# A change to a kernel

A Trainium2 kernel in raw Bass. Each change is traced through the code before it is run; then its result is given, and at the end why.

## The inputs

The reference program's inputs, by name, type and shape:

~~~text
L0_attn_x: float32 [4, 256, 256]
L0_attn_Wq: float32 [128, 256]
L0_attn_Wk: float32 [128, 256]
L0_attn_Wv: float32 [256, 256]
L0_attn_Wog: float32 [256, 256]
L0_attn_Wig: float32 [8, 256]
L0_attn_big: float32 [8]
L0_attn_Wfg: float32 [8, 256]
L0_attn_bfg: float32 [8]
L0_attn_gamma: float32 [8, 32]
L0_attn_Wout: float32 [256, 256]
L0_ffn_router_w: float32 [16, 256]
L0_ffn_expert_bias: float32 [16]
L0_ffn_gate_proj: float32 [16, 256, 224]
L0_ffn_up_proj: float32 [16, 256, 224]
L0_ffn_down_proj: float32 [16, 224, 256]
L1_attn_Wq: float32 [128, 256]
L1_attn_Wk: float32 [128, 256]
L1_attn_Wkg1: float32 [16, 256]
L1_attn_Wkg2: float32 [128, 16]
L1_attn_bkg2: float32 [128]
L1_attn_Wv: float32 [256, 256]
L1_attn_Wg: float32 [256, 256]
L1_attn_bg: float32 [256]
L1_attn_Wo: float32 [256, 256]
L1_ffn_gate_weight: float32 [32, 256]
L1_ffn_gate_up_proj: float32 [32, 192, 256]
L1_ffn_down_proj: float32 [32, 256, 96]
L1_ffn_layer_alpha: float32 []
~~~

## The kernel

This version passes the check below. Parts that the changes do not touch are left out, as marked.

~~~python
import itertools
from contextlib import ExitStack
import concourse.bass as bass
from concourse import mybir
ALU = mybir.AluOpType
ACT = mybir.ActivationFunctionType
F32 = mybir.dt.float32
# ... lines 8 to 16 stand in the diff
    NT = T // P
    KD = D // P
    TB = S // P
# ... lines 20 to 30 left out
    EPS_LN = 1e-5
    TAU = 0.05
    E0, I0 = a["gateup0"].shape[0], a["gateup0"].shape[2] // 2
    PAIR, QUAD = 2, 4
    E1, I1 = a["gateup1"].shape[0] * QUAD, a["gateup1"].shape[2] // 2 // QUAD
    V0, O0, Q0, K0, IG0, FG0 = 0, D, 2 * D, 2 * D + P, 2 * D + 2 * P, 2 * D + 2 * P + 32
# ... lines 37 to 39 left out
    with ExitStack() as ctx:
        def sb(name, shape, dt=F32):
            return ctx.enter_context(nc.sbuf_tensor(name, shape, dt))
        def sem(name):
            return ctx.enter_context(nc.semaphore(name))
# ... lines 45 to 50 stand in the diff
        zb = sb("zb", [P, BANK], BF16)
        head_masks = sb("head_masks", [P, 4])
        gate_b = sb("gate_b", [P, 2])
# ... lines 54 to 58 left out
        bg = sb("bg", [1, D])
        wkg2 = sb("wkg2", [16, P])
        iota_e = sb("iota_e", [P, E1])
        first8 = sb("first8", [P, 8])
        sums = sb("sums", [P, E0 + E1 + NH1])
        wr_sum = sums[:, 0:E0 + E1]
        head_sum = sums[:, E0 + E1:E0 + E1 + NH1]
# ... lines 66 to 71 stand in the diff
        XL = sb("XL", [P, KD, T], F32R)
        HTH, HTL = XH, XL
        OGATE = sb("OGATE", [P, NT, D])
# ... lines 75 to 78 left out
        FA_WORDS = KD * T + KD * W0C + VXC + DV0 + 2 * T + KD * D + 2 * BANK
        SQ = sb("SQ", [P, 4, D])
        FA = sb("FA", [P, FA_WORDS])
        at = 0
        def take(n):
            nonlocal at
            at += n
            return FA[:, at - n:at]
# ... lines 87 to 95 left out
        DEC = take(T)
        KT = take(T)
        STATE = take(2 * T).rearrange("p (s t) -> p s t", s=2)
# ... lines 99 to 104 stand in the diff
        W0H = RA[:, 0:KD * W0C].rearrange("p (k n) -> p k n", k=KD)
        W0L = RA[:, KD * W0C:2 * KD * W0C].rearrange("p (k n) -> p k n", k=KD)
        VTH = RA[:, 0:KD * T].rearrange("p (k t) -> p k t", k=KD)
        VTL = RA[:, KD * T:2 * KD * T].rearrange("p (k t) -> p k t", k=KD)
# ... lines 109 to 116 left out
        WRT = sb("WRT", [P, KD, E0 + E1])
        WRC = E0 + E1
# ... lines 119 to 124 stand in the diff
        NMH = sb("NMH", [P, S], F32R)
        NML = sb("NML", [P, S])
        NMD = sb("NMD", [P, 3 * P], F32R)
        BGH, BGL = NMH[0:1, 0:D], NMD[0:1, 0:D]
        ATF = sb("ATF", [P, 2, TB, P])
        EW = sb("EW", [P, 2, 3 * P])
        WW = sb("WW", [P, 3, 3 * P])
        st = sb("st", [P, NT, 6])
        mv = sb("mv", [P, NT, 2])
        rstd = sb("rstd", [P, NT])
        rv = sb("rv", [P, NT])
        nb = sb("nb", [P, NT])
# ... lines 137 to 143 left out
        EQ = sb("EQ", [P, NT, E1])
        rsum = sb("rsum", [P, NT])
# ... lines 146 to 151 stand in the diff
        t3 = sb("t3", [P, NT, 8])
        CW = sb("CW", [P, NT, E1])
        MG = KD * 2 * I0
        MD = 2 * D
        EG = sb("EG", [P, 2, MG])
        ED = sb("ED", [P, 2, MD])
        EGH = sb("EGH", [P, 2, MG], F32R)
        EGL = sb("EGL", [P, 2, MG], F32R)
        EDH = sb("EDH", [P, 2, MD], F32R)
        EDL = sb("EDL", [P, 2, MD], F32R)
        round_mark = sb("round_mark", [P, 3])
        SIL = sb("SIL", [P, 2, 256])
        WEIGHTS = [WW[:, 0, :], WW[:, 1, :], WW[:, 2, :], SIL[:].rearrange("p a c -> p (a c)")[:, 0:3 * P]]
        MI = 3 * P
        HH = SQ[:].rearrange("p a d -> p (a d)")[:, 0:2 * MI].rearrange("p (s c) -> p s c", s=2)
        EHH = sb("EHH", [P, 2, MI], F32R)
        EHL = sb("EHL", [P, 2, MI], F32R)
        ld_const = sem("ld_const")
# ... lines 170 to 177 left out
        ld_exp = [sem("ld_exp0"), sem("ld_exp1")]
# ... lines 179 to 183 left out
        w0v_hi = sem("w0v_hi")
        x0_split = sem("x0_split")
        pool_chain = sem("pool_chain")
        v_centred = sem("v_centred")
# ... lines 188 to 197 left out
        w_split = sem("w_split")
# ... lines 199 to 222 left out
        tp_done = sem("tp_done")
        hi_done = sem("hi_done")
        lo_done = sem("lo_done")
        y_done = sem("y_done")
        ln_var = sem("ln_var")
        ln_rstd = sem("ln_rstd")
        ln_bias = sem("ln_bias")
        x_dve = sem("x_dve")
        x_act = sem("x_act")
# ... lines 232 to 236 left out
        exp_split = sem("exp_split")
# ... lines 238 to 243 left out
        dn_done = sem("dn_done")
# ... lines 245 to 258 left out
        s_done = sem("s_done")
        qs_done = sem("qs_done")
# ... lines 261 to 266 stand in the diff
            def link(self, ins):
                ins.then_inc(self.s, 1)
                self.n += 1
                self.eng.wait_ge(self.s, self.n)
            def mark(self, ins):
                ins.then_inc(self.s, 1)
                self.n += 1
                return self.n
            def need(self, n):
                self.eng.wait_ge(self.s, n)
# ... lines 277 to 281 left out
        def wait_x(eng, n, t):
            eng.wait_ge(x_act if t // 2 % 2 else x_dve, n * (NT // 2) + 2 * (t // 4) + t % 2 + 1)
        class Moe:
# ... lines 285 to 297 left out
            def buffers(self, par):
                flat = lambda x: x[:].rearrange("p a c -> p (a c)")
                if self.parts == 1:
                    g = [x[:, par, 0:self.gcols] for x in (EG, EGH, EGL)]
                    d = [x[0:self.IP, par, 0:self.dcols] for x in (ED, EDH, EDL)]
                elif par == 0:
                    g = [flat(x)[:, 0:self.gcols] for x in (EG, EGH, EGL)]
                    d = [flat(x)[:, 0:self.dcols] for x in (ED, EDH, EDL)]
                else:
                    n = self.gcols
                    g = [FA[:, 0:n], RA[:, 0:n], RA[:, n:2 * n]]
                    d = [FA[:, GLA_WORDS:GLA_WORDS + self.dcols], RA[:, 2 * n:2 * n + self.dcols],
# ... lines 310 to 317 stand in the diff
        def run_units(eng, m, now, later, between=None):
            base = UB[m.n]
            def step(pos, u, have_past):
                for j in range(max(m.parts, len(later))):
# ... lines 322 to 333 left out
            with eng.Fori(1, m.total // m.body) as i:
                for pos in range(m.body):
                    step(pos, i * m.body + (base + pos), True)
            for pos in range(max(lag for _, lag in later)):
# ... lines 338 to 343 stand in the diff
        HEADS_AT, SQUARE_AT, SUMS_AT = (4, 5), (5, 6), (6, 7)
        HEAD_ORDER = (0, 3, 1, 2, 4, 7, 5, 6)
        block = ctx.enter_context(nc.Block())
        @block.sync
        def _(sp):
            sp.dma_start(XT, a["xT"].rearrange("(k p) t -> p k t", p=P)).then_inc(ld_xt, 16)
            sp.dma_start(W0T, a["w0T"].rearrange("(k p) n -> p k n", p=P)).then_inc(ld_w0, 16)
            consts = [(ident[:], a["ident"]), (identb[:], a["identb"]), (futb[:], a["futb"]),
# ... lines 352 to 358 stand in the diff
            sp.dma_start(WRT[:], a["wrT"].rearrange("(k p) n -> p k n", p=P)).then_inc(ld_wr, 16)
# ... lines 360 to 365 stand in the diff
                gate_up, src = (a["gateup0"], a["down0"]) if m.n == 0 else (a["gateup1"], a["down1"])
                land_g, _, _, land_d, _, _ = m.buffers(par)
                sp.dma_start(land_g.rearrange("p (k c) -> p k c", k=KD),
                             gate_up[bass.ds(e, 1)].rearrange("o (k p) i -> p (o k) i", p=P)
                             ).then_inc(ld_exp[par], 16)
                sp.dma_start(land_d.rearrange("p (c d) -> p c d", d=D),
                             src[bass.ds(e, 1)].rearrange("o (c p) d -> p (o c) d", p=m.IP)
                             ).then_inc(ld_exp[par], 16)
# ... lines 374 to 386 left out
        def _(pool):
# ... lines 388 to 390 left out
            def split(hi, lo, src):
                ch.link(pool.tensor_scalar(hi, src, 1.0, 0.0, ALU.mult, ALU.add))
                return pool.tensor_tensor(lo, src, hi.bitcast(F32), ALU.subtract)
            pool.wait_ge(ld_w0, 16)
            pool.tensor_scalar(W0H[:, :, Q0:Q0 + 2 * P], W0T[:, :, Q0:Q0 + 2 * P], 1.0, 0.0, ALU.mult, ALU.add
                               ).then_inc(w0_hi, 1)
# ... lines 397 to 403 stand in the diff
            split(WO0H[:], WO0L[:], WO0T).then_inc(w_split, 1)
            pool.wait_ge(ld_wr, 16)
            split(WRS[:, :, 0:WRC], WRS[:, :, WRC:2 * WRC], WRT[:]).then_inc(w_split, 1)
            pool.wait_ge(v_centred, 2)
            split(W1H[:], W1L[:], W1T).then_inc(w_split, 1)
            pool.wait_ge(ld_wo1, 16)
            split(WO1H[:], WO1L[:], WO1T).then_inc(w_split, 1)
# ... lines 411 to 413 left out
            def split_expert(m, par, loaded, free_at, ordinal):
                pool.wait_ge(ld_exp[par], loaded)
                if free_at is not None:
                    pool.wait_ge(dn_done, free_at)
                pool.tensor_tensor(round_mark[:, 0:1], round_mark[:, 1:2], round_mark[:, 2:3], ALU.add)
                g, gh, gl, d, dh, dl = m.buffers(par)
                pool.tensor_scalar(gh, g, 1.0, 0.0, ALU.mult, ALU.add).then_inc(pool_chain, 1)
                pool.tensor_scalar(dh, d, 1.0, 0.0, ALU.mult, ALU.add).then_inc(pool_chain, 1)
                pool.wait_ge(pool_chain, ordinal * 2 + (chained + 2))
                pool.tensor_tensor(gl, g, gh.bitcast(F32), ALU.subtract)
                pool.tensor_tensor(dl, d, dh.bitcast(F32), ALU.subtract
                                   ).then_inc(exp_split, 1)
            split(BGH, BGL, bg[:]).then_inc(w_split, 1)
            chained = ch.n
            loads = 16 * 2
# ... lines 429 to 440 stand in the diff
                if v >= 2:
                    pool.wait_ge(qs_used, v - 1)
                c = slice(BANK if v == DV1 - 1 else 0, T)
                pool.tensor_tensor(QS[:, v % 2, c], STATE[:, v % 2, c], QT[:, c], ALU.mult).then_inc(qs_done, 1)
# ... lines 445 to 450 left out
        def _(act):
            ch = Counter(act, act_chain)
            warmed = itertools.count()
            def warm(func):
                c = next(warmed)
                act.activation(act_scratch[:, c:c + 1], ident[:, 0:1], func)
# ... lines 457 to 483 left out
            for u in range((B + 1) * NH0):
                b, h = u // NH0, u % NH0
                if b < B:
# ... lines 487 to 491 left out
                    act.activation(EW[:, u % 2, S:S + P], bank(u % 2)[:, S:S + P], ACT.Exp,
                                   bias=ATF[:, 0, 1, c:c + 1]).then_inc(e_ready, 1)
# ... lines 494 to 500 left out
            def head_rstd(n, nh):
                warm(ACT.Sqrt)
                act.wait_ge(var_ready, n + 1)
                act.activation(hr[:, :, 0:nh], hr[:, :, 0:nh], ACT.Sqrt).then_inc(rstd_ready, 1)
            def hi_parts(n, dst):
                for p in range(NT // 2):
                    act.wait_ge(tp_done, n * (NT // 2) + p + 1)
                    act.activation(dst[:, :, p * 2 * P:(p + 1) * 2 * P].rearrange("p k (t c) -> p t k c", t=2),
# ... lines 509 to 517 stand in the diff
                                       bias=nb[:, t:t + 1], scale=rstd[:, t:t + 1]).then_inc(x_act, 1)
                warm(ACT.Exp)
            def evacuate_logits(n):
                act.wait_ge(rt_mm, 3 * n + 1)
                act.activation(LT[:, 0:BANK], bank(0)[0:2 * WRC, :], ACT.Copy).then_inc(lt_read, 1)
# ... lines 523 to 526 left out
            def moe_act(m):
                IP, I = m.IP, m.I
                def silu(pos, u, j):
                    s, q = (pos * m.parts + j) % 2, m.part(u, j)
                    act.wait_ge(gu_done, q + 1)
                    wait_past(act, h_ready, q - 1)
                    act.activation(SIL[:, s, 0:I], bank(s)[:, 0:I], ACT.Silu).then_inc(sil_done, 1)
                def hi(pos, u):
                    s = pos % 2
                    act.wait_ge(ht_done, u + 1)
# ... lines 537 to 551 stand in the diff
            def value_hi(k, b0):
                for hf in range(2):
                    act.wait_ge(vt_mm, 2 * k + hf + 1)
                    act.activation(VTH[:, k, hf * BANK:(hf + 1) * BANK], bank(b0 + hf), ACT.Copy).then_inc(vt_hi, 1)
# ... lines 556 to 590 left out
            moe_act(MOES[1])
            layernorm(3, XA)
        @block.vector
# ... lines 594 to 599 stand in the diff
            def weights_lo(c0, cn):
                dve.tensor_tensor(W0L[:, :, c0:c0 + cn], W0T[:, :, c0:c0 + cn],
                                  W0H[:, :, c0:c0 + cn].bitcast(F32), ALU.subtract).then_inc(x0_split, 1)
            dve.wait_ge(w0_hi, 1)
            weights_lo(Q0, 2 * P)
            def centre_values(view, nh):
                acc = hn[:, 0:KD, 0:nh]
                for k in range(KD):
                    ins = dve.tensor_reduce(hn[:, k, 0:nh], view(k), AX_X, ALU.add)
                ch.link(ins)
                ch.link(dve.tensor_scalar(acc, acc, -1.0 / (D // nh), None, ALU.mult))
                for k in range(KD):
# ... lines 612 to 618 stand in the diff
            dve.wait_ge(w0_hi, 2)
            weights_lo(O0, D)
# ... lines 621 to 696 left out
            def lo_parts(n, dst, hi):
                for p in range(NT // 2):
                    dve.wait_ge(hi_done, n * (NT // 2) + p + 1)
                    ap = lambda x: x[:, :, p * 2 * P:(p + 1) * 2 * P].rearrange("p k (t c) -> p t k c", t=2)
                    for t in range(2):
                        ins = dve.tensor_tensor(ap(dst)[:, t], bank(p).rearrange("p (t k c) -> p t k c", t=2, k=KD)[:, t],
                                                ap(hi).bitcast(F32)[:, t], ALU.subtract)
                    ins.then_inc(lo_done, 1)
            def layernorm(n, dst, y, count):
                for p in range(NT // 2):
                    dve.wait_ge(y, count(p))
                    for t in (2 * p, 2 * p + 1):
                        stats = ch.mark(dve.bn_stats(st[:, t, :], bank(4 + p)[:, (t % 2) * D:(t % 2 + 1) * D]))
                ch.need(stats)
                for t in range(NT):
                    ins = dve.bn_aggr(mv[:, t, :], st[:, t, :])
# ... lines 713 to 719 stand in the diff
                    if t // 2 % 2 == 0:
                        dve.tensor_scalar(dst[:, t, :], bank(4 + t // 2)[:, (t % 2) * D:(t % 2 + 1) * D],
                                          mv[:, t, 0:1], rstd[:, t:t + 1], ALU.subtract, ALU.mult).then_inc(x_dve, 1)
# ... lines 723 to 768 left out
            def combine(m, i):
# ... lines 770 to 781 left out
                if i % 3 == 0:
                    ins = dve.tensor_tensor(eq, iota_e[:, e0:e1].unsqueeze(1).unsqueeze(3).broadcast_to(shape),
                                            each(tif[:]), ALU.is_equal)
                elif i % 3 == 1:
                    ins = dve.tensor_tensor(eq, eq, each(t2[:]), ALU.mult)
# ... lines 787 to 790 left out
            def moe_dve(m):
                I, IP = m.I, m.IP
                W = I // m.pair
                def gate_up(pos, u, part):
# ... lines 795 to 799 left out
                    for j in range(m.pair):
# ... lines 801 to 807 left out
                        ins = dve.scalar_tensor_tensor(
# ... lines 809 to 811 left out
                def lo(pos, u):
                    s = pos % 2
                    dve.wait_ge(hhi_done, u + 1)
                    c = slice(0, m.IC * P)
                    dve.tensor_tensor(EHL[0:IP, s, c], bank(2 + s)[0:IP, c], EHH[0:IP, s, c].bitcast(F32),
# ... lines 817 to 836 stand in the diff
                                  ALU.add).then_inc(g_read, 1)
            halves = [slice(hf * BANK, (hf + 1) * BANK) for hf in range(2)]
# ... lines 839 to 883 left out
            for p in range(NT // 2):
                dve.wait_ge(o_mm, p + 1)
                o = bank(p).rearrange("p (t v h) -> p t h v", t=2, v=DV1)
                for t in range(2):
                    ins = dve.tensor_tensor(OGATE[:, 2 * p + t, :].rearrange("p (h v) -> p h v", h=NH1), o[:, t],
# ... lines 889 to 904 left out
        def _(pe):
            def mm3(o, lhs, rhs, start, stop):
                n = 3 * len(lhs)
                i = 0
                for (lh, ll), (rh, rl) in zip(lhs, rhs):
                    for l, r in ((lh, rh), (lh, rl), (ll, rh)):
                        ins = pe.matmul(o, l, r, start=start and i == 0, stop=stop and i == n - 1,
                                        skip_group_check=True)
                        i += 1
                return ins
            def xs(t):
                return [(XH[:, k, t * P:(t + 1) * P], XL[:, k, t * P:(t + 1) * P]) for k in range(KD)]
            def xm(hf):
                return [(XH[:, k, hf * BANK:(hf + 1) * BANK], XL[:, k, hf * BANK:(hf + 1) * BANK]) for k in range(KD)]
            def ws(wh, wl, c, n):
                return [(wh[:, k, c:c + n], wl[:, k, c:c + n]) for k in range(KD)]
# ... lines 921 to 934 left out
            for g, c in ((2, Q0), (4, K0)):
                for hf in range(2):
                    mm3(bank(g + hf), ws(W0H, W0L, c, P), xm(hf), True, True).then_inc(qk_mm, 1)
            pe.wait_ge(x0_split, 3)
            for t in range(NT):
                if t >= 2:
                    pe.wait_ge(vo_done, t - 1)
                mm3(bank(6 + t % 2), xs(t), ws(W0H, W0L, 0, 2 * D), True, True).then_inc(vo_mm, 1)
            def gates_to_tokens(src, dst):
# ... lines 944 to 950 stand in the diff
            def decays(u):
                r = bank(u % 2)
# ... lines 953 to 958 left out
                pe.matmul(own, identb[:], futb[:].unsqueeze(1).broadcast_to([P, 2, P]), start=False, stop=True,
                          skip_group_check=True).then_inc(r_ready, 1)
            def scores(p):
# ... lines 962 to 964 left out
                for tt, c0 in enumerate((0, S)):
                    for u in (2 * p, 2 * p + 1):
                        h = HEAD_ORDER[u % NH0]
                        rows = slice(32 * (h // 2), 32 * (h // 2) + 32)
# ... lines 969 to 1052 left out
            def moe_pe(m):
# ... lines 1054 to 1057 left out
                def gate_up(pos, u, j):
                    s, par = (pos * m.parts + j) % 2, pos // m.units
                    if pos % m.units == 0 and j == 0:
                        first = (u - (base + pos)) // m.units if not isinstance(u, int) else 0
                        pe.wait_ge(exp_split, first + (EB[m.n] + par + 1))
                    wait_past(pe, h_ready, m.part(u, j) - 1)
                    wh, wl = [x.rearrange("p (k c) -> p k c", k=KD)[:, :, j * 2 * I:(j + 1) * 2 * I]
                              for x in m.buffers(par)[1:3]]
                    ins = mm3(bank(s)[:, 0:2 * I], xs(pos % m.units), ws(wh, wl, 0, 2 * I), True, True)
                    ins.then_inc(gu_done, 1)
                def turn(pos, u):
                    s = pos % 2
                    pe.wait_ge(h_ready, m.part(u, m.parts - 1) + 1)
                    wait_past(pe, hlo_done, u - 1)
                    for j in range(IC):
                        ins = pe.transpose(bank(2 + s)[0:IP, j * P:(j + 1) * P], HH[:, s, j * IP:(j + 1) * IP], ident[:])
                    ins.then_inc(ht_done, 1)
                def down(pos, u):
                    s, par = pos % 2, pos // m.units
                    pe.wait_ge(hlo_done, u + 1)
                    t = pos % m.units
                    lhs = [(EHH[0:IP, s, c * P:(c + 1) * P], EHL[0:IP, s, c * P:(c + 1) * P]) for c in range(IC)]
                    dh, dl = m.buffers(par)[4:6]
                    rhs = [(dh[:, c * D:(c + 1) * D], dl[:, c * D:(c + 1) * D]) for c in range(IC)]
                    ins = mm3(bank(4 + t // 2)[:, (t % 2) * D:(t % 2 + 1) * D], lhs, rhs, False, True)
# ... lines 1083 to 1088 stand in the diff
            transposes(0, HC, lambda t: pe.wait_ge(gated, t + 1))
            pe.wait_ge(w_split, 1)
            project(0, WO0H, WO0L)
# ... lines 1092 to 1098 stand in the diff
                for hf in range(2):
                    if after is not None:
                        pe.wait_ge(*after(hf))
                    mm3(bank(b0 + hf), ws(W1H, W1L, c, P), xm(hf), True, True).then_inc(done, 1)
            feature_major(4, Z1, g_mm, lambda hf: (lo_done, 2 * (NT // 2) + 2 * (hf + 1)))
            for hf in range(2):
                mm3(bank(hf), ws(W1H, W1L, V1, P), xm(hf), True, True).then_inc(vt_mm, 1)
# ... lines 1106 to 1197 left out
def kernel(**inputs):
# ... lines 1199 to 1202 left out
    B, S, D = g["L0_attn_x"].shape
    P = 128
# ... lines 1205 to 1208 left out
    rows = np.arange(P)
# ... lines 1210 to 1223 left out
    bf = ml_dtypes.bfloat16
    futb = np.where(rows[:, None] > rows[None, :], -1e30, 0.0).astype(bf)
    block2 = np.zeros((P, 2, 2 * NH1), f32)
    for i in range(2):
        block2[rows, i, i * NH1 + rows // DK1] = 1
    sums = np.concatenate([np.tile(np.eye(48, dtype=f32), (3, 1))[0:P],
                           np.tile(np.eye(NH1, dtype=f32), (P // NH1, 1))], 1)
# ... lines 1231 to 1233 left out
    arrays = {
# ... lines 1235 to 1239 left out
        "w1T": np.concatenate([wv1, g["L1_attn_Wg"], g["L1_attn_Wq"], g["L1_attn_Wk"],
                               np.tile(g["L1_attn_Wkg1"], (8, 1))]).T,
        "wo1T": g["L1_attn_Wo"].T,
        "wrT": np.concatenate([g["L0_ffn_router_w"], g["L1_ffn_gate_weight"]]).T,
        "gate_b": np.stack([np.tile(g["L0_attn_big"], P // NH0), np.tile(g["L0_attn_bfg"], P // NH0)], 1),
# ... lines 1245 to 1259 left out
        "rep1": rep1,
        "iota_e": rowsof(np.arange(32, dtype=f32)),
# ... lines 1262 to 1267 stand in the diff
    for name, v in arrays.items():
        v = np.ascontiguousarray(v)
# ... lines 1270 to 1275 left out
~~~

## The check

Each version is built for the chip and then run in the instruction-level simulator with its race detector on. The run must end, and the outputs must be finite and agree with the reference within bounds. A version can fail by a data race, a semaphore race, a deadlock, NaN or inf, wrong values, a read of memory that it has not written, or a refusal by the build. The simulator fills memory that was never written with NaN and refuses most reads of bytes that still belong to an earlier tile.

## Change 1, to the kernel above

~~~diff
--- before.py
+++ after.py
@@ -8,9 +8,11 @@
 F32R = mybir.dt.float32r
 BF16 = mybir.dt.bfloat16
 U32 = mybir.dt.uint32
+I32 = mybir.dt.int32
 AX_X = mybir.AxisListType.X
 P = 128
 BANK = 512
+NCONST = 18
 def build_kernel(nc, a, out):
     B, S, D = a["x"].shape
     T = B * S
@@ -45,6 +47,11 @@
         PS = ctx.enter_context(nc.psum_tensor("PS", [P, 8, BANK], F32))
         def bank(n):
             return PS[:, n, :]
+        TOP0 = 4
+        SLOT_TILES = (T * TOP0 - E0) // P + E0
+        TABLE = 48
+        xg = nc.dram_tensor("xg", (SLOT_TILES * P, D), F32).ap()
+        yg = nc.dram_tensor("yg", (SLOT_TILES * P, D), F32).ap()
         ident = sb("ident", [P, P])
         identb = sb("identb", [P, P], BF16)
         futb = sb("futb", [P, P], BF16)
@@ -66,6 +73,12 @@
         block2 = sb("block2", [P, 2, 2 * NH1])
         sel0 = sb("sel0", [P, B * NH0], F32R)
         rep1 = sb("rep1", [P, 8, P], F32R)
+        earlier = sb("earlier", [P, P], BF16)
+        tile_no = sb("tile_no", [1, TABLE])
+        signs = sb("signs", [1, E0])
+        chosen, onesb = zb[:, 0:NT * E0], zb[:, NT * E0:NT * E0 + P]
+        tile_needs, tile_par, tiles_to = [bg[:, c:c + n].bitcast(I32)
+                                          for c, n in ((0, TABLE), (TABLE, TABLE), (2 * TABLE, E0))]
         XA = sb("XA", [P, NT, D])
         XB = sb("XB", [P, NT, D])
         XH = sb("XH", [P, KD, T], F32R)
@@ -99,6 +112,13 @@
         QS = take(2 * T).rearrange("p (s t) -> p s t", s=2)
         OT = take(KD * T).rearrange("p (k t) -> p k t", k=KD)
         GLA_WORDS = at
+        picks = FA[:, 0:NT * E0 * TOP0].rearrange("p (t e k) -> p t e k", t=NT, e=E0)
+        picks2 = FA[:, NT * E0 * TOP0:2 * NT * E0 * TOP0].rearrange("p (t e k) -> p t e k", t=NT, e=E0)
+        passed = FA[0:1, 1024:1024 + TABLE * E0].rearrange("p (i e) -> p i e", i=TABLE)
+        tile_no_f = FA[0:1, 1024 + TABLE * E0:1024 + TABLE * E0 + TABLE]
+        XG = FA[:, 2048:3072].rearrange("p (s d) -> p s d", s=4)
+        YO = FA[:, 3072:4096].rearrange("p (s d) -> p s d", s=4)
+        GT = FA[:, 4096:4096 + 20 * D].rearrange("p (s d) -> p s d", s=20)
         OSQ = [SQ[:].rearrange("p a d -> p (a d)"), QS[:, 0, :]]
         KG, KGL = OT[:, 0, :], OT[:, 1, :]
         RA = sb("RA", [P, max(2 * KD * W0C, 2 * KD * T)], F32R)
@@ -119,6 +139,8 @@
         WRS = sb("WRS", [P, KD, 2 * WRC], F32R)
         GI = sb("GI", [P, S])
         GF = sb("GF", [P, S])
+        slots_f = GI[:, 0:NT * TOP0]
+        etiles, elast, efirst = [GI[:, NT * TOP0 + n * E0:NT * TOP0 + (n + 1) * E0] for n in range(3)]
         NL = sb("NL", [P, S])
         AS = sb("AS", [P, S])
         MX = sb("MX", [P, S])
@@ -146,6 +168,7 @@
         rbest = sb("rbest", [P, NT])
         top = sb("top", [P, NT, 8])
         tix = sb("tix", [P, NT, 8], U32)
+        slots = tix[:].rearrange("p t k -> p (t k)")[:, 0:NT * TOP0]
         tif = sb("tif", [P, NT, 8])
         t1 = sb("t1", [P, NT, 8])
         t2 = sb("t2", [P, NT, 8])
@@ -261,6 +284,29 @@
         qs_last = sem("qs_last")
         o_mm = sem("o_mm")
         qs_used = sem("qs_used")
+        zero_set = sem("zero_set")
+        xg_zero = sem("xg_zero")
+        mask_ready = sem("mask_ready")
+        rank_mm = sem("rank_mm")
+        slots_ready = sem("slots_ready")
+        tables_ready = sem("tables_ready")
+        scattered = sem("scattered")
+        xg_ld = [sem(f"xg_ld{i}") for i in range(4)]
+        yg_st = [sem(f"yg_st{i}") for i in range(4)]
+        back_ld = [sem(f"back_ld{i}") for i in range(5)]
+        gu_split = sem("gu_split")
+        sx_tp = sem("sx_tp")
+        sx_hi = sem("sx_hi")
+        sx_lo = sem("sx_lo")
+        sgu_done = sem("sgu_done")
+        ssil_done = sem("ssil_done")
+        sh_ready = sem("sh_ready")
+        sht_done = sem("sht_done")
+        shh_done = sem("shh_done")
+        shl_done = sem("shl_done")
+        tiles_done = sem("tiles_done")
+        y_evac = sem("y_evac")
+        back_used = sem("back_used")
         class Counter:
             def __init__(self, eng, s):
                 self.eng, self.s, self.n = eng, s, 0
@@ -310,8 +356,8 @@
                          flat(W1H)[:, 0:self.dcols]]
                 return g + d
         MOES = [Moe(0, E0, I0, 1, 1, 2, 4), Moe(1, E1, I1, PAIR, QUAD // PAIR, 3, 8)]
-        UB = [0, MOES[0].total, MOES[0].total + MOES[1].total]
-        UP = [0, MOES[0].total * MOES[0].parts]
+        UB = [0, 0, MOES[1].total]
+        UP = [0, 0]
         EB = [0, MOES[0].E, MOES[0].E + MOES[1].E]
         xd = a["x"].rearrange("b (n p) d -> p (b n) d", p=P)
         outd = out.rearrange("b (n p) d -> p (b n) d", p=P)
@@ -338,6 +384,7 @@
                 for fn, lag in later:
                     if pos < lag:
                         fn((pos - lag) % m.body, base + m.total + pos - lag)
+        LN_BASE = (0, 1, 1 + NT // 2, 2 + NT // 2)
         SQUARES_AT = 12
         LATE_VALUES_AT = 1
         FLOOR_AT, EVAC_AT, TOKENS_AT = 2, 1, 4
@@ -352,7 +399,8 @@
                       (head_masks[:], a["head_masks"]), (gate_b[:], a["gate_b"]), (gamma[:], a["gamma"]),
                       (bias_r0[:], a["bias_r0"]), (alpha[:], a["alpha"]), (bkg[:], a["bkg"]), (bg[:], a["bg"]),
                       (wkg2[:], a["wkg2T"]), (iota_e[:], a["iota_e"]), (first8[:], a["first8"]),
-                      (block2[:], a["block2"]), (sums[:], a["sums"])]
+                      (block2[:], a["block2"]), (sums[:], a["sums"]), (earlier[:], a["earlier"]),
+                      (tile_no[:], a["tile_no"]), (signs[:], a["signs"])]
             for dst, src in consts:
                 sp.dma_start(dst, src).then_inc(ld_const, 16)
             sp.dma_start(WO0T, a["wo0T"].rearrange("(k p) n -> p k n", p=P)).then_inc(ld_wo0, 16)
@@ -360,6 +408,10 @@
             sp.dma_start(W1T, a["w1T"].rearrange("(k p) n -> p k n", p=P)).then_inc(ld_w1, 16)
             sp.dma_start(WO1T, a["wo1T"].rearrange("(k p) n -> p k n", p=P)).then_inc(ld_wo1, 16)
             sp.dma_start(XA[:], xd).then_inc(ld_x, 16)
+            sp.wait_ge(zero_set, 1)
+            sp.dma_start(xg.rearrange("(n p) d -> p n d", p=P),
+                         EQ[:].rearrange("p t e -> p (t e)").unsqueeze(1).broadcast_to([P, SLOT_TILES, D])
+                         ).then_inc(xg_zero, 16)
             def load_expert(m, e, par, free_at):
                 if free_at is not None:
                     sp.wait_ge(exp_split, free_at)
@@ -397,7 +449,7 @@
             pool.tensor_scalar(W0H[:, :, O0:O0 + D], W0T[:, :, O0:O0 + D], 1.0, 0.0, ALU.mult, ALU.add
                                ).then_inc(w0_hi, 1)
             ch.link(pool.memset(round_mark[:], 0.0))
-            pool.wait_ge(ld_const, 16 * 15)
+            pool.wait_ge(ld_const, 16 * NCONST)
             pool.wait_ge(ld_wo0, 16)
             for k in range(KD):
                 ch.link(pool.tensor_scalar(WO0T[:, k, :], WO0T[:, k, :], gamma[:, k:k + 1], 0.0, ALU.mult, ALU.add))
@@ -429,12 +481,45 @@
             m = MOES[0]
             for e in range(2):
                 split_expert(m, e % 2, loads, None, e)
-            with pool.Fori(1, m.E // 2) as i:
-                for par in range(2):
-                    split_expert(m, par, i * loads + loads, i * m.body + (par + 1) * m.units - m.body, i * 2 + par)
+            pool.tensor_tensor(round_mark[:, 0:1], round_mark[:, 1:2], round_mark[:, 2:3], ALU.add).then_inc(gu_split, 2)
+            pool.wait_ge(xg_zero, 16)
+            pool.wait_ge(slots_ready, 1)
+            for t in range(NT):
+                wait_x(pool, 0, t)
+                for k in range(TOP0):
+                    n = t * TOP0 + k
+                    pool.indirect_dma_start(
+                        out=xg, out_offset=bass.IndirectOffsetOnAxis(ap=slots[:, n:n + 1], axis=0),
+                        in_=XB[:, t, :], in_offset=None).then_inc(scattered, 16)
+            pool.wait_ge(tables_ready, 1)
+            for e in range(2, m.E):
+                free_at = pool.value_load(tiles_to[0:1, e - 2:e - 1], min_val=1, max_val=SLOT_TILES)
+                g, gh, gl, d, dh, dl = m.buffers(e % 2)
+                pool.wait_ge(ld_exp[e % 2], loads * (e // 2 + 1))
+                pool.wait_ge(sgu_done, free_at)
+                pool.tensor_tensor(round_mark[:, 0:1], round_mark[:, 1:2], round_mark[:, 2:3], ALU.add)
+                pool.tensor_scalar(gh, g, 1.0, 0.0, ALU.mult, ALU.add).then_inc(pool_chain, 1)
+                pool.wait_ge(pool_chain, chained + 2 * e + 1)
+                pool.tensor_tensor(gl, g, gh.bitcast(F32), ALU.subtract).then_inc(gu_split, 1)
+                pool.wait_ge(tiles_done, free_at)
+                pool.tensor_tensor(round_mark[:, 0:1], round_mark[:, 1:2], round_mark[:, 2:3], ALU.add)
+                pool.tensor_scalar(dh, d, 1.0, 0.0, ALU.mult, ALU.add).then_inc(pool_chain, 1)
+                pool.wait_ge(pool_chain, chained + 2 * e + 2)
+                pool.tensor_tensor(dl, d, dh.bitcast(F32), ALU.subtract).then_inc(exp_split, 1)
+            for r in range(4):
+                pool.wait_ge(yg_st[r], 16 * len(range(r, SLOT_TILES, 4)))
+            for t in range(NT):
+                if t >= 5:
+                    pool.wait_ge(back_used, t - 4)
+                for k in range(TOP0):
+                    n = t * TOP0 + k
+                    pool.indirect_dma_start(
+                        out=GT[:, n % 20, :], out_offset=None, in_=yg,
+                        in_offset=bass.IndirectOffsetOnAxis(ap=slots[:, n:n + 1], axis=0)).then_inc(back_ld[t % 5], 16)
             m = MOES[1]
             had = loads * (EB[1] // 2)
-            split_expert(m, 0, had + loads, UB[1], EB[1])
+            pool.wait_ge(tiles_done, SLOT_TILES)
+            split_expert(m, 0, had + loads, None, EB[1])
             pool.wait_ge(q_ready, 4)
             for v in range(DV1):
                 pool.wait_ge(s_done, v + 1)
@@ -509,9 +594,9 @@
                                    bank(p).rearrange("p (t k c) -> p t k c", t=2, k=KD), ACT.Copy).then_inc(hi_done, 1)
             def layernorm(n, dst):
                 warm(ACT.Sqrt)
-                act.wait_ge(ln_var, n + 1)
+                act.wait_ge(ln_var, LN_BASE[n] + 1)
                 act.activation(rstd[:], rv[:], ACT.Sqrt).then_inc(ln_rstd, 1)
-                act.wait_ge(ln_bias, n + 1)
+                act.wait_ge(ln_bias, LN_BASE[n] + 1)
                 for t in range(NT):
                     if t // 2 % 2:
                         act.activation(dst[:, t, :], bank(4 + t // 2)[:, (t % 2) * D:(t % 2 + 1) * D], ACT.Identity,
@@ -537,15 +622,72 @@
                     wait_past(act, dn_done, u - 1)
                     act.activation(EHH[0:IP, s, 0:m.IC * P], bank(2 + s)[0:IP, 0:m.IC * P], ACT.Copy).then_inc(hhi_done, 1)
                 run_units(act, m, silu, [(hi, 1)])
+            def load_tile(i):
+                act.dma_start(XG[:, i % 4, :], xg[i * P:(i + 1) * P, :]).then_inc(xg_ld[i % 4], 16)
+            def store_tile(i):
+                act.wait_ge(y_evac, i + 1)
+                act.dma_start(yg[i * P:(i + 1) * P, :], YO[:, i % 4, :]).then_inc(yg_st[i % 4], 16)
+            def sparse_act():
+                I, IP, IC, N = MOES[0].I, MOES[0].IP, MOES[0].IC, SLOT_TILES
+                def tokens_hi(i):
+                    act.wait_ge(sx_tp, i + 1)
+                    c = slice((i % 8) * P, (i % 8 + 1) * P)
+                    act.activation(XH[:, :, c], bank(2 + i % 2)[:, 0:D].rearrange("p (k c) -> p k c", k=KD), ACT.Copy
+                                   ).then_inc(sx_hi, 1)
+                act.wait_ge(scattered, 16 * NT * TOP0)
+                for i in range(3):
+                    load_tile(i)
+                tokens_hi(0)
+                for i in range(N + 3):
+                    if i + 1 < N:
+                        tokens_hi(i + 1)
+                    if i + 3 < N:
+                        if i >= 1:
+                            act.wait_ge(sx_tp, i)
+                        load_tile(i + 3)
+                    if i < N:
+                        act.wait_ge(sgu_done, i + 1)
+                        if i >= 2:
+                            act.wait_ge(sh_ready, i - 1)
+                        act.activation(SIL[:, i % 2, 0:I], bank(i % 2)[:, 0:I], ACT.Silu).then_inc(ssil_done, 1)
+                    if 0 <= i - 1 < N:
+                        v = i - 1
+                        act.wait_ge(sht_done, v + 1)
+                        if v >= 2:
+                            act.wait_ge(tiles_done, v - 1)
+                        act.activation(EHH[0:IP, v % 2, 0:IC * P], bank(4 + v % 2)[0:IP, 0:IC * P], ACT.Copy
+                                       ).then_inc(shh_done, 1)
+                    if 0 <= i - 3 < N:
+                        store_tile(i - 3)
+                    if 0 <= i - 2 < N:
+                        v = i - 2
+                        act.wait_ge(tiles_done, v + 1)
+                        if v >= 4:
+                            act.wait_ge(yg_st[v % 4], 16 * (v // 4))
+                        act.activation(YO[:, v % 4, :], bank(6 + v % 2)[:, 0:D], ACT.Copy).then_inc(y_evac, 1)
+            def layernorm_pairs(dst, hi):
+                warm(ACT.Sqrt)
+                for p in range(NT // 2):
+                    two = slice(2 * p, 2 * p + 2)
+                    act.wait_ge(ln_var, 1 + p + 1)
+                    act.activation(rstd[:, two], rv[:, two], ACT.Sqrt).then_inc(ln_rstd, 1)
+                    if p % 2:
+                        act.wait_ge(ln_bias, 1 + p + 1)
+                        for t in (2 * p, 2 * p + 1):
+                            act.activation(dst[:, t, :], XB[:, t, :], ACT.Identity, bias=nb[:, t:t + 1],
+                                           scale=rstd[:, t:t + 1]).then_inc(x_act, 1)
+                    act.wait_ge(tp_done, 2 * (NT // 2) + p + 1)
+                    act.activation(hi[:, :, p * 2 * P:(p + 1) * 2 * P].rearrange("p k (t c) -> p t k c", t=2),
+                                   bank(p).rearrange("p (t k c) -> p t k c", t=2, k=KD), ACT.Copy).then_inc(hi_done, 1)
+                warm(ACT.Exp)
             head_rstd(0, NH0)
             hi_parts(0, HTH)
             layernorm(0, XB)
             hi_parts(1, XH)
             evacuate_logits(0)
             router_exp(0, E0)
-            moe_act(MOES[0])
-            layernorm(1, XA)
-            hi_parts(2, XH)
+            sparse_act()
+            layernorm_pairs(XA, XH)
             for hf in range(2):
                 act.wait_ge(g_mm, hf + 1)
                 act.activation(KGL[0:16, hf * BANK:(hf + 1) * BANK], bank(4 + hf)[0:16, :], ACT.Copy).then_inc(z_ready, 1)
@@ -594,6 +736,7 @@
         def _(dve):
             ch = Counter(dve, dve_chain)
             dve.memset(zb[:], 0.0).then_inc(zb_set, 1)
+            dve.memset(EQ[:], 0.0).then_inc(zero_set, 1)
             for k in range(KD):
                 dve.wait_ge(xt_hi, k + 1)
                 dve.tensor_tensor(XL[:, k, :], XT[:, k, :], XH[:, k, :].bitcast(F32), ALU.subtract)
@@ -612,7 +755,7 @@
                     ins = dve.tensor_tensor(view(k), view(k), col(hn[:, k, 0:nh], D // nh), ALU.add)
                 return ins
             centre_values(lambda k: W0T[:, k, V0:V0 + D].rearrange("p (h v) -> p h v", h=NH0), NH0).then_inc(v_centred, 1)
-            dve.wait_ge(ld_const, 16 * 15)
+            dve.wait_ge(ld_const, 16 * NCONST)
             dve.tensor_scalar(gate_bs[:], gate_b[:], 1.0 / CAP, None, ALU.mult).then_inc(gate_bias, 1)
             dve.memset(VX[:, :, :, DV0:DV0 + 1], 1.0)
             dve.memset(VXF[:, VXC:VXC + DV0], 1.0).then_inc(ones_set, 1)
@@ -713,7 +856,7 @@
                 ch.link(ins)
                 ch.link(dve.tensor_scalar(rv[:], mv[:, :, 1], EPS_LN, None, ALU.add))
                 dve.reciprocal(rv[:], rv[:]).then_inc(ln_var, 1)
-                dve.wait_ge(ln_rstd, n + 1)
+                dve.wait_ge(ln_rstd, LN_BASE[n] + 1)
                 dve.scalar_tensor_tensor(out=nb[:], in0=mv[:, :, 0], scalar=-1.0, in1=rstd[:], op0=ALU.mult,
                                          op1=ALU.mult).then_inc(ln_bias, 1)
                 for t in range(NT):
@@ -817,20 +960,106 @@
                                       ALU.subtract).then_inc(hlo_done, 1)
                 run_units(dve, m, gate_up, [(lo, 1)], lambda slot: combine(m, 3 + slot))
                 ch.need(combined[0])
+            def dispatch():
+                te = "p (t e) -> p t e"
+                dve.memset(onesb, 1.0)
+                ch.link(dve.tensor_tensor(picks, iota_e[:, 0:E0].unsqueeze(1).unsqueeze(3).broadcast_to([P, NT, E0, TOP0]),
+                                          tif[:, :, 0:TOP0].unsqueeze(2).broadcast_to([P, NT, E0, TOP0]), ALU.is_equal))
+                with nc.allow_low_precision(reason="the sums are zero or one"):
+                    dve.tensor_reduce(chosen.rearrange(te, t=NT), picks, AX_X, ALU.add).then_inc(mask_ready, 1)
+                dve.wait_ge(rank_mm, 1)
+                ranks = bank(3)[:, 0:NT * E0].rearrange(te, t=NT)
+                counts = bank(3)[:, NT * E0:(NT + 1) * E0]
+                big = float(1 << 23)
+                ch.link(dve.tensor_scalar(etiles, counts, 63.25, 1.0 / P, ALU.add, ALU.mult))
+                ch.link(dve.tensor_scalar(etiles, etiles, big, None, ALU.add))
+                ch.link(dve.tensor_scalar(etiles, etiles, -big, 1.0, ALU.add, ALU.max))
+                ch.link(dve.tensor_tensor_scan(elast, etiles, etiles, 0.0, ALU.add, ALU.max))
+                ch.link(dve.tensor_tensor(efirst, elast, etiles, ALU.subtract))
+                rk = CW[:].rearrange("p t e -> p (t e)")[:, 0:NT * E0].rearrange(te, t=NT)
+                ch.link(dve.scalar_tensor_tensor(out=rk, in0=efirst.unsqueeze(1).broadcast_to([P, NT, E0]),
+                                                 scalar=float(P), in1=ranks, op0=ALU.mult, op1=ALU.add))
+                ch.link(dve.tensor_tensor(picks2, picks, rk.unsqueeze(3).broadcast_to([P, NT, E0, TOP0]), ALU.mult))
+                ch.link(dve.tensor_reduce(slots_f.rearrange("p (t k) -> p t k", t=NT),
+                                          picks2.rearrange("p t e k -> p t k e"), AX_X, ALU.add))
+                dve.tensor_copy(slots, slots_f).then_inc(slots_ready, 1)
+                shape = [1, TABLE, E0]
+                dve.wait_ge(w_split, 5)
+                ch.link(dve.tensor_tensor(passed, elast[0:1, :].unsqueeze(1).broadcast_to(shape),
+                                          tile_no[:].unsqueeze(2).broadcast_to(shape), ALU.is_le))
+                ch.link(dve.tensor_reduce(tile_no_f, passed, AX_X, ALU.add))
+                ch.link(dve.tensor_scalar(tile_needs, tile_no_f, E0 - 1.0, 1.0, ALU.min, ALU.add))
+                ch.link(dve.tensor_tensor(passed, passed, signs[:].unsqueeze(1).broadcast_to(shape), ALU.mult))
+                ch.link(dve.tensor_reduce(tile_no_f, passed, AX_X, ALU.add))
+                ch.link(dve.tensor_copy(tile_par, tile_no_f))
+                dve.tensor_copy(tiles_to, elast[0:1, :]).then_inc(tables_ready, 1)
+            def sparse_dve():
+                I, IP, IC, N = MOES[0].I, MOES[0].IP, MOES[0].IC, SLOT_TILES
+                def tokens_lo(i):
+                    dve.wait_ge(sx_hi, i + 1)
+                    c = slice((i % 8) * P, (i % 8 + 1) * P)
+                    dve.tensor_tensor(XL[:, :, c], bank(2 + i % 2)[:, 0:D].rearrange("p (k c) -> p k c", k=KD),
+                                      XH[:, :, c].bitcast(F32), ALU.subtract).then_inc(sx_lo, 1)
+                tokens_lo(0)
+                for i in range(N + 1):
+                    if i + 1 < N:
+                        tokens_lo(i + 1)
+                    if i < N:
+                        dve.wait_ge(ssil_done, i + 1)
+                        if i >= 2:
+                            dve.wait_ge(sht_done, i - 1)
+                        dve.tensor_tensor(HH[:, i % 2, 0:I], SIL[:, i % 2, 0:I], bank(i % 2)[:, I:2 * I], ALU.mult
+                                          ).then_inc(sh_ready, 1)
+                    if i >= 1:
+                        v = i - 1
+                        dve.wait_ge(shh_done, v + 1)
+                        dve.tensor_tensor(EHL[0:IP, v % 2, 0:IC * P], bank(4 + v % 2)[0:IP, 0:IC * P],
+                                          EHH[0:IP, v % 2, 0:IC * P].bitcast(F32), ALU.subtract).then_inc(shl_done, 1)
+            def combine_tokens(dst, lo, hi):
+                for p in range(NT // 2):
+                    two = slice(2 * p, 2 * p + 2)
+                    for t in (2 * p, 2 * p + 1):
+                        dve.wait_ge(back_ld[t % 5], 16 * TOP0 * (t // 5 + 1))
+                        for k in range(TOP0):
+                            ins = dve.scalar_tensor_tensor(out=XB[:, t, :], in0=GT[:, (t * TOP0 + k) % 20, :],
+                                                           scalar=t2[:, t, k:k + 1], in1=XB[:, t, :], op0=ALU.mult,
+                                                           op1=ALU.add)
+                            if k == TOP0 - 1:
+                                ins.then_inc(back_used, 1)
+                            else:
+                                ch.link(ins)
+                        dve.wait_ge(back_used, t + 1)
+                        stats = ch.mark(dve.bn_stats(st[:, t, :], XB[:, t, :]))
+                    ch.need(stats)
+                    for t in (2 * p, 2 * p + 1):
+                        ins = dve.bn_aggr(mv[:, t, :], st[:, t, :])
+                    ch.link(ins)
+                    ch.link(dve.tensor_scalar(rv[:, two], mv[:, two, 1], EPS_LN, None, ALU.add))
+                    dve.reciprocal(rv[:, two], rv[:, two]).then_inc(ln_var, 1)
+                    dve.wait_ge(ln_rstd, 1 + p + 1)
+                    dve.scalar_tensor_tensor(out=nb[:, two], in0=mv[:, two, 0], scalar=-1.0, in1=rstd[:, two],
+                                             op0=ALU.mult, op1=ALU.mult).then_inc(ln_bias, 1)
+                    if p % 2 == 0:
+                        for t in (2 * p, 2 * p + 1):
+                            dve.tensor_scalar(dst[:, t, :], XB[:, t, :], mv[:, t, 0:1], rstd[:, t:t + 1], ALU.subtract,
+                                              ALU.mult).then_inc(x_dve, 1)
+                    dve.wait_ge(hi_done, 2 * (NT // 2) + p + 1)
+                    ap = lambda x: x[:, :, p * 2 * P:(p + 1) * 2 * P].rearrange("p k (t c) -> p t k c", t=2)
+                    for t in range(2):
+                        ins = dve.tensor_tensor(ap(lo)[:, t], bank(p).rearrange("p (t k c) -> p t k c", t=2, k=KD)[:, t],
+                                                ap(hi).bitcast(F32)[:, t], ALU.subtract)
+                    ins.then_inc(lo_done, 1)
             apply_rstd(0, NH0)
             lo_parts(0, HTL, HTH)
             dve.wait_ge(w_split, 3)
             layernorm(0, XB, y_done, lambda p: 2 * p + 2)
             lo_parts(1, XL, XH)
             softmax(0, E0, bias_r0[:])
+            dispatch()
             normalise(t2, top, 4, None).then_inc(weights_ready, 1)
             dve.wait_ge(weights_ready, 1)
-            for i in range(3):
-                combine(MOES[0], i)
-            ch.need(combined[0])
-            moe_dve(MOES[0])
-            layernorm(1, XA, dn_done, lambda p: UB[1] - NT + 2 * p + 2)
-            lo_parts(2, XL, XH)
+            sparse_dve()
+            combine_tokens(XA, XL, XH)
             for hf in range(2):
                 dve.wait_ge(g_mm, 3 + hf)
                 dve.tensor_scalar(KG[:, hf * BANK:(hf + 1) * BANK], bank(6 + hf), bkg[:, 0:1], None,
@@ -944,7 +1173,7 @@
                 for tt in range(TB):
                     ins = pe.transpose(dst[:, tt * P:(tt + 1) * P], src[:, tt * P:(tt + 1) * P], ident[:])
                 ins.then_inc(gt_mm, 1)
-            pe.wait_ge(ld_const, 16 * 15)
+            pe.wait_ge(ld_const, 16 * NCONST)
             pe.wait_ge(k_ready, 2)
             pe.wait_ge(nm_ready, 2)
             gates_to_tokens(AS, bank(4))
@@ -1083,6 +1312,63 @@
                     ins.then_inc(dn_done, 1)
                 run_units(pe, m, gate_up, [(turn, 1), (down, 2)])
                 pe.wait_ge(dn_done, base + m.total)
+            def ranks():
+                pe.wait_ge(mask_ready, 1)
+                pe.matmul(bank(3)[:, 0:NT * E0], earlier[:], chosen, start=True, stop=False, skip_group_check=True)
+                for t in range(NT):
+                    out = bank(3)[:, (t + 1) * E0:(NT + 1) * E0].rearrange("p (n e) -> p n e", e=E0)
+                    ins = pe.matmul(out, onesb, chosen[:, t * E0:(t + 1) * E0].unsqueeze(1).broadcast_to([P, NT - t, E0]),
+                                    start=False, stop=(t == NT - 1), skip_group_check=True)
+                ins.then_inc(rank_mm, 1)
+            def sparse_pe():
+                m, N = MOES[0], SLOT_TILES
+                I, IP, IC = m.I, m.IP, m.IC
+                def take(i):
+                    pe.wait_ge(xg_ld[i % 4], 16 * (i // 4 + 1))
+                    if i >= 2:
+                        pe.wait_ge(sx_lo, i - 1)
+                    for k in range(KD):
+                        ins = pe.transpose(bank(2 + i % 2)[:, k * P:(k + 1) * P], XG[:, i % 4, k * P:(k + 1) * P], ident[:])
+                    ins.then_inc(sx_tp, 1)
+                pars, needs = {}, {}
+                def gate_up(i):
+                    pars[i] = pe.value_load(tile_par[0:1, i:i + 1], min_val=0, max_val=1)
+                    needs[i] = pe.value_load(tile_needs[0:1, i:i + 1], min_val=1, max_val=m.E)
+                    pe.wait_ge(gu_split, needs[i])
+                    pe.wait_ge(sx_lo, i + 1)
+                    if i >= 2:
+                        pe.wait_ge(sh_ready, i - 1)
+                    wh, wl = [x[:, bass.ds(pars[i], 1), 0:m.gcols].rearrange("p o (k c) -> p (o k) c", k=KD)
+                              for x in (EGH, EGL)]
+                    mm3(bank(i % 2)[:, 0:2 * I], xs(i % 8), ws(wh, wl, 0, 2 * I), True, True).then_inc(sgu_done, 1)
+                def turn(i):
+                    pe.wait_ge(sh_ready, i + 1)
+                    if i >= 2:
+                        pe.wait_ge(shl_done, i - 1)
+                    for j in range(IC):
+                        ins = pe.transpose(bank(4 + i % 2)[0:IP, j * P:(j + 1) * P], HH[:, i % 2, j * IP:(j + 1) * IP], ident[:])
+                    ins.then_inc(sht_done, 1)
+                def down(i):
+                    pe.wait_ge(exp_split, needs[i])
+                    pe.wait_ge(shl_done, i + 1)
+                    if i >= 2:
+                        pe.wait_ge(y_evac, i - 1)
+                    lhs = [(EHH[0:IP, i % 2, c * P:(c + 1) * P], EHL[0:IP, i % 2, c * P:(c + 1) * P]) for c in range(IC)]
+                    dh, dl = [x[0:IP, bass.ds(pars[i], 1), 0:m.dcols].rearrange("p o (c d) -> p (o c) d", c=IC)
+                              for x in (EDH, EDL)]
+                    mm3(bank(6 + i % 2)[:, 0:D], lhs, [(dh[:, c, :], dl[:, c, :]) for c in range(IC)], True, True
+                        ).then_inc(tiles_done, 1)
+                pe.wait_ge(tables_ready, 1)
+                take(0)
+                for i in range(N + 2):
+                    if i + 1 < N:
+                        take(i + 1)
+                    if i < N:
+                        gate_up(i)
+                    if 0 <= i - 1 < N:
+                        turn(i - 1)
+                    if 0 <= i - 2 < N:
+                        down(i - 2)
             pe.wait_ge(hc_ready, NT)
             pe.wait_ge(ld_x, 16)
             residual(XA)
@@ -1092,7 +1378,8 @@
             transposes(1, XB, lambda t: wait_x(pe, 0, t))
             pe.wait_ge(w_split, 2)
             router(0, 1, 0, E0)
-            moe_pe(MOES[0])
+            ranks()
+            sparse_pe()
             transposes(2, XA, lambda t: wait_x(pe, 1, t))
             pe.wait_ge(w_split, 4)
             def feature_major(b0, c, done, after=None):
@@ -1262,6 +1549,9 @@
         "first8": rowsof(np.arange(8, 0, -1).astype(f32)),
         "block2": block2,
         "sums": sums,
+        "earlier": (rows[:, None] < rows[None, :]).astype(bf),
+        "tile_no": np.arange(48, dtype=f32)[None],
+        "signs": np.where(np.arange(16) % 2 == 0, 1, -1).astype(f32)[None],
     }
     nc = bacc.Bacc("TRN2", target_bir_lowering=False, num_devices=1)
     feeds, aps = {}, {}
~~~

### Trace

1. Inventory, in diff order.
- NCONST = 18; I32.
- DRAM `xg`, `yg`; TOP0, SLOT_TILES, TABLE.
- SBUF `earlier`, `tile_no`, `signs`; aliases on `zb` (chosen, onesb) and `bg` (three int tables).
- FA aliases picks, picks2, passed, tile_no_f, XG, YO, GT; GI aliases; `slots` on `tix`.
- New semaphores; UB and UP zeroed for MOE 1; LN_BASE.
- SP: zero fill of xg. Pool: scatter, per-expert splits, gather.
- Act: sparse_act, layernorm_pairs. DVE: dispatch, sparse_dve, combine_tokens. PE: ranks, sparse_pe, banks 0-7.
- Host: three arrays.

2. Sizes. EQ viewed `p (t e)` must be D wide: NT*E1 = 8*32 = 256. With T = 1024 and E0 = 16, SLOT_TILES = 4080//128 + 16 = 47, and TABLE is 48. `bg` uses 48+48+16 = 112 of 256. `zb` uses 128+128 of 512. GI uses 32+48 = 80 of 256. In FA: picks 0:512, picks2 512:1024, passed 1024:1792, tile_no_f 1792:1840, XG 2048:3072, YO 3072:4096, GT 4096:9216. FA_WORDS printed terms are 2048 + 1664 + VXC + DV0 + 2048 + 512 + 1024, where W0C and VXC are defined in omitted lines; with 8 heads of 33 columns over 8 tiles VXC is about 2112, so the end is past 9216. The SBUF growth is 256+192+64 bytes; the total cannot be formed.

3. Constants. The list grew from 15 to 18 DMAs, and Pool, DVE and PE wait for `16 * NCONST`. The counts agree.

4. Does anything overwrite the zero source EQ before the fill lands? The printed writer is `combine`, now used only for MOE 1, after back_ld, hence after Pool's `pool.wait_ge(xg_zero, 16)`. Softmax internals are omitted.

5. Can the slot arithmetic be wrong? `earlier[p,q] = p<q` gives an exclusive rank within a tile. Matmul t adds column sums of tile t to blocks t+1..8, which is NT-t blocks, so block 8 holds totals. Block 8 was not written by the start=True matmul, but that start clears the bits of the whole bank, so t=0 overwrites there; the Trainium skill's PSUM page states this zero region. Bank 3 was read by lo_parts before mask_ready, and `take(1)` comes after tables_ready.

6. Rounding: count 0 gives 63.25/128, so 0, raised to 1; 128 gives 191.25/128 = 1.494, so 1; 129 gives 1.502, so 2. The scan computes max(state+e, e), a running sum. With j empty experts the total is at most (4080+j)/128+16 with j at most 12, still 47. Every slot lies below 47*128, and slots are unique inside one scatter.

7. Operands. picks is [P,8,16,4], three free dims. `rk` reads one PSUM input. The bf16 reduce is inside allow_low_precision. GpSimd touches only SBUF and DRAM. The scan and scalar_tensor_tensor inputs all start at partition 0. `.then_inc(gu_split, 2)` is an odd increment: the Trainium skill's overview lists compute increments as 1. Whether the builder enforces that is not printed. The marker follows the splits in Pool's queue, and every core finishes earlier work first.

8. Tables. Needs = min(passed,15)+1; parity is the alternating sum, so e odd gives 1. A padding tile has 16 passed: needs 16, parity 0, so expert 14's buffers, finite and unused. `pool.wait_ge(tiles_done, SLOT_TILES)` guards them before MOE 1 overwrites. `bg` is overwritten only after `dve.wait_ge(w_split, 5)`: WO0, WRS, W1, WO1, BG make five.

9. Expert splits. gu_split is 2, then expert e brings it to e+1, equal to needs. Overwriting parity e%2 waits for `tiles_to[e-2]`, the end of expert e-2's tiles, first on sgu_done, then on tiles_done. pool_chain: e=2 waits chained+5 and +6; experts 0 and 1 gave 4. MOE 1 begins with ordinal 16, chained+34, right after 32.

10. Can Pool and PE block each other? Before gate_up(i), with i the first tile of expert e+1, Pool must finish expert e's down split, needing tiles_done >= elast[e-2]. PE has issued down(0..i-3), a count of i-2 = elast[e]-2, and each expert has at least one tile, so elast[e-2] <= elast[e]-2. It is met exactly in the tight case. down(i-2) for the first tile of expert f needs tiles_done >= elast[f-2] <= i-3; satisfied too.

11. Pipeline, i=0, 10, 46. Bank 2+i%2: take(10) waits sx_lo 9, tile 8. XG: load_tile(13) at i=10 waits sx_tp 10, tile 9, same slot 1. XH slot: tokens_hi(11) overwrites tile 3, after sgu_done 10. Banks 0/1: gate_up(10) waits sh_ready 9. SIL, HH: the same distance of two. EHH: v=9 waits tiles_done 8, tile 7. EHL follows shh_done. Bank 6/7: down(10) waits y_evac 9. YO: v=8 waits yg_st[0] 32, tiles 0 and 4. At i=49 Act stores tile 46.

12. Act/DVE/PE cycle: Act at i waits sx_tp i+2; PE's take(i+1) needs sx_lo i, given by DVE's previous trips. Act's evacuation of i-2 needs down(i-2), needing shl_done i-1 from DVE trip i-1. No cycle appears.

13. DRAM. Act loads xg after `scattered` 16*32 = 512. Gather waits yg_st 16*12, 12, 12, 11 = 47 stores. The full counts mean landed data. GT reuse at t=5 waits back_used 1; back_ld[0] reaches 64 then 128. XB is changed only after scatters landed. yg is fully written.

14. Layernorm counters. Values: n=0 uses 1, pairs 2..5, n=2 uses 6, n=3 uses 7; LN_BASE = (0,1,5,6). x_dve and x_act get two per pair, four each, matching wait_x. tp, hi and lo counts are 8+p+1. Act waits tp for pair p only after its own ln_rstd, which DVE needs for x at even p, and after its own x at odd p, so the alternation advances.

15. Removed moe waits: dn_done and gu_done no longer count MOE 0, and UB, UP are 0 for MOE 1. Banks 4-7 were read by layernorm(0), and PE's transposes waited wait_x for all t.

16. Aliases: is picks over live FA data? XT appears to be the first region, loaded at start with W1T and WO1T, so those cannot share it; the take order is omitted. `zb` loses its zeros: later uses as a zero operand are in omitted lines, so this stays open. `tif` completion at softmax's end is likewise omitted. `tix` is rewritten only by the next softmax, after the gathers.

17. Weighing. No printed line yields a fault. Residual risks are `zb`, the increment of 2 and the dynamic waits. The riskiest new access is Pool overwriting EGH/EDH while PE reads a register-chosen half, closed by `pool.wait_ge(sgu_done, free_at)` and `pool.wait_ge(tiles_done, free_at)`. The forecast is a pass.

Verdict before the run: it passes the check (chance of passing: 75 in 100).

### Result

The version passed the check.

## Why change 1 passed

A near version failed with a data race:

~~~text
RaceCondition: Single-core race (core 0)
WRITE(RA) without proper synchronization with prior op READ(RA) which is PE instruction #54, but this WRITE is only synchronized with PE instructions through #0.
Prior Instruction I-4399 :  PE Matmult out=[dt.float32@PS_set+2560:[[4096, 128], [1, 512]]] in=[dt.float32r@XL_set+512:[[2048, 128], [1, 512]], dt.float32r@RA_set+4:[[4096, 128], [1, 128]]] start_tensor_calc=False stop_tensor_calc=False tile_size=(128, 128) tile_position=(0, 0) 
[cut]
~~~

From that version to this one (the hunks that bear on the fault; 19 others are left out):

~~~diff
--- before.py
+++ after.py
@@ -48,6 +48,6 @@
         def bank(n):
             return PS[:, n, :]
-        K0 = 4
-        SLOT_TILES = (T * K0 - E0) // P + E0
+        TOP0 = 4
+        SLOT_TILES = (T * TOP0 - E0) // P + E0
         TABLE = 48
         xg = nc.dram_tensor("xg", (SLOT_TILES * P, D), F32).ap()
~~~

The place where this could most easily break is a name. The kernel unpacks `V0, O0, Q0, K0, IG0, FG0`, with `K0` equal to `2 * D + P`, which is 640. PE later uses it as a weight column in `for g, c in ((2, Q0), (4, K0))`. The passing version calls the new expert count `TOP0 = 4`, so `K0` stays 640. Pool rounds those columns in the slice `Q0:Q0 + 2 * P`.

The near version wrote `K0 = 4` in the same function, so the key projection read from column 4. The message fits: `RA_set+4` with `[1, 128]` is W0H columns 4 to 131 at k=0. `PS_set+2560` is bank 5, the second half of group 4. `XL_set+512` is the matching `rl` operand. Those columns belong to the value weights, prepared separately. The later RA write had synchronised with PE only through #0, not #54. Its instruction is cut from the message; likely it is the value-column rounding. Without the race, the keys would still use wrong weights (not run).

The code and message decide the case: a Python rebinding changes every later use of the name. The 19 hunks left out between the near version and this one are not tested by this message.

On a chip. No chip run of this version is shown, and a pass in the simulator leaves that open.

The trace in hindsight. No single step decided the forecast; steps 5 to 14 close the routing arithmetic, buffer reuse and counters with numbers that recount correctly, including 47 tiles, LN_BASE (0, 1, 5, 6) and 512 for `scattered`. The trace did not compare the new name `TOP0` with the offsets already bound, which is what the near version broke. Steps 2 and 16 rested on left-out lines for VXC, the FA order, later uses of `zb` and the end of softmax. The pass settles these doubts for this checker, and also the build's acceptance of `.then_inc(gu_split, 2)` from step 7.

To carry over. When a change adds a short constant to a large function, search for that name among the values already bound there and recompute every later slice that uses it, including slices the diff does not show.
